# A change to a kernel

A Trainium2 kernel in raw Bass. Each change is traced through the code before it is run; then its result is given, and at the end why.

## The inputs

From the reference program:

~~~python
kernel_name = 'mk_decoder_postln_d2_seqx_r8_5cd9e2'
~~~

The reference program's inputs, by name, type and shape:

~~~text
x: float32 [32, 64, 128]
ctx_1024: float32 [32, 64, 128]
L0_attn_ln1_g: float32 [128]
L0_attn_ln1_b: float32 [128]
L0_attn_ln2_g: float32 [128]
L0_attn_ln2_b: float32 [128]
L0_attn_W1: float32 [128, 512]
L0_attn_b1: float32 [512]
L0_attn_W2: float32 [512, 128]
L0_attn_b2: float32 [128]
L0_xattn_Wq: float32 [128, 128]
L0_xattn_bq: float32 [128]
L0_xattn_Wk: float32 [128, 128]
L0_xattn_bk: float32 [128]
L0_xattn_Wv: float32 [128, 128]
L0_xattn_bv: float32 [128]
L0_xattn_Wo: float32 [128, 128]
L0_xattn_bo: float32 [128]
L0_ffn_wg: float32 [128, 8]
L0_ffn_w1: float32 [8, 128, 512]
L0_ffn_b1: float32 [8, 512]
L0_ffn_w2: float32 [8, 512, 128]
L0_ffn_b2: float32 [8, 128]
L1_attn_W_write: float32 [128, 128]
L1_attn_W_read: float32 [128, 128]
L1_attn_decay: float32 []
L1_attn_log_alpha: float32 []
L1_xattn_w: float32 [128]
L1_xattn_u: float32 [128]
L1_ffn_attention_mask: float32 [4, 1, 512, 512]
L1_ffn_position_ids: int32 [4, 512]
L1_ffn_router_w: float32 [128, 1]
L1_ffn_router_b: float32 [1]
L1_ffn_wq: float32 [128, 128]
L1_ffn_wk: float32 [128, 128]
L1_ffn_wv: float32 [128, 128]
L1_ffn_wo: float32 [128, 128]
L1_ffn_w1: float32 [128, 512]
L1_ffn_w2: float32 [512, 128]
L1_ffn_ln1: float32 [128]
L1_ffn_ln2: float32 [128]
~~~

## The kernel

This version passes the check below. Parts that the changes do not touch are left out, as marked.

~~~python
from contextlib import ExitStack
import numpy as np
import concourse.bass as bass
from concourse import mybir
F32 = mybir.dt.float32
BF16 = mybir.dt.bfloat16
I32 = mybir.dt.int32
U32 = mybir.dt.uint32
ALU = mybir.AluOpType
ACT = mybir.ActivationFunctionType
AX = mybir.AxisListType.X
B, S, D = 32, 64, 128
T = B * S
P = 128
NT = T // P
NQ = NT // 4
H, HD = 16, 8
# ... lines 18 to 20 left out
E, TOPK = 8, 2
CAP = TOPK * ((T + E - 1) // E)
CT = CAP // P
LN_EPS = 1e-5
RMS_EPS = 1e-6
NEG = -1e30
KEEP = int(0.125 * S)
# ... lines 28 to 32 left out
def constants():
# ... lines 34 to 74 left out
    at, cols = {}, []
# ... lines 76 to 80 left out
        at[name] = (n, a.shape[1])
# ... lines 82 to 85 left out
def build(nc, io):
    with ExitStack() as ctx:
        def sb(name, shape, dt=F32):
            return ctx.enter_context(nc.sbuf_tensor(name, [P] + shape, dt))
        def sem(name):
            return ctx.enter_context(nc.semaphore(name))
        x_tok = sb("x_tok", [NT, D])
        x_side = sb("x_side", [NT, D])
        work = sb("work", [NT, D])
        xT0 = sb("xT0", [T + 1])
        xT = xT0[:, 1:T + 1]
        ctxT = sb("ctxT", [T])
        q_diag = sb("q_diag", [NT, 2, P])
        k_comp = sb("k_comp", [NT, 2, S])
# ... lines 100 to 102 left out
        probs = sb("probs", [2, H * S])
# ... lines 104 to 111 left out
        mv = sb("mv", [NT, 2])
        var_e = sb("var_e", [NT])
        rstd = sb("rstd", [NT])
# ... lines 115 to 118 left out
        row_index_bf = sb("row_index_bf", [P], BF16)
        rows = sb("rows", [8, D])
        cols = sb("cols", [64])
# ... lines 122 to 132 left out
        hT_flat = hT[:, :, :, :].rearrange("p a f n -> p (a f n)")
        wcomb = sb("wcomb", [4 * P])
# ... lines 135 to 153 left out
        ROUTE = {"onehot": 0, "logits": 256, "eq": 384, "gate": 512, "tot": 640, "run": 896, "at": 1152, "m0": 1408,
                 "m1": 1424, "c": 1440, "e": 1456, "square": 1472, "twice": 1488, "plus": 1504}
        place = sb("place", [2, E * CT], I32)
# ... lines 157 to 163 stand in the diff
        choice_rows = nc.dram_tensor("choice_rows", (TOPK * T + E * CAP, D), F32, kind="Internal").ap()
        def expert_x(e):
            return q_diag[:, 2 * e:2 * e + 2].rearrange("p t g n -> p (t g) n")
        def expert_y(e):
            return probsT[:, e % 2, 0:512].rearrange("p (t d) -> p t d", d=D)
        def fetched(k, t):
            return x_side[:, t] if k == 0 else k_comp[:, t].rearrange("p g s -> p (g s)")
        with_b2 = routing[:, :].rearrange("p (t d) -> p t d", d=D)
        def route(name, n):
            return routing[:, ROUTE[name]:ROUTE[name] + n]
        sel_pad = mw1[:, 0]
        def sel(t, own=False):
# ... lines 176 to 181 left out
        def row_weights(q):
            return by_row(0, S, q)
# ... lines 184 to 199 left out
        def masked(q):
            return scratch[:, (q % 2) * 512:(q % 2 + 1) * 512]
        def values_sb(q):
            return scratch[:, 1024 + (q % 2) * 512:1024 + (q % 2 + 1) * 512]
# ... lines 204 to 207 left out
        def con_at(name):
            a, n = CONST_AT[name]
            return con[:, a:a + n]
        ident = con_at("ident")
        COL = {"bq": 0, "bk": 2, "b1": 4, "u": 8, "w": 9, "ln1": 10, "ln2": 11, "router": 12, "decay": 13,
               "log_alpha": 14, "router_b": 15, "ln1_g": 16, "ln1_b": 17, "half_alpha": 18, "log_gamma": 19, "ed": 20, "eg": 21,
               "t": 22, "t2": 23, "t3": 24, "bq_scaled": 25, "router_of": 32}
# ... lines 215 to 221 stand in the diff
        s_quad_in = [sem(f"quad_in{q}") for q in range(NQ)]
        s_q_in = [sem(f"queries_in{q}") for q in range(NQ)]
        s_w = sem("s_w")
# ... lines 225 to 227 left out
        s_dve = sem("s_dve")
# ... lines 229 to 231 left out
        def names(stage, *what):
            return {n: sem(f"{stage}_{n}") for n in what}
        class Chain:
            def __init__(self, eng, s):
                self.eng, self.s, self.n = eng, s, 0
            def mark(self, ins):
                self.n += 1
                ins.then_inc(self.s, 1)
                return self.n
            def wait(self, n):
                self.eng.wait_ge(self.s, n)
            def __call__(self, ins):
                self.wait(self.mark(ins))
# ... lines 245 to 249 left out
        att["self"]["seeded"], att["cross"]["seeded"] = sem("self_seeded"), sem("cross_seeded")
        LNS = ("stats", "rstd", "y", "yT", "yT_out")
        norm_sems = names("norm", *LNS)
# ... lines 253 to 260 stand in the diff
        s_mh, s_mhT, s_mo = (sem(n) for n in ("moe_h", "moe_hT", "moe_out"))
        s_norm1 = names("norm1", "summed", "shift")
        s_side, s_shift = sem("s_side"), sem("s_shift")
        s_kv, s_q, s_v_free, s_k_free, s_q_free = (sem(n) for n in ("s_kv", "s_q", "s_v_free", "s_k_free", "s_q_free"))
        s_oT, s_oTs, s_wo = sem("s_oT"), sem("s_oTs"), sem("s_wo")
        s_r = names("route", "logits", "chosen", "ranks", "gap", "exp", "slots", "rows", "hot", "found")
        s_moe = names("experts", "zeroed", "stored", "turned", "xT", "out")
        s_moe_in = [sem(f"moe_in{e}") for e in range(E)]
# ... lines 269 to 274 stand in the diff
        RG_B = ((0, 0), (0, 1), (1, 0), (1, 1))
        QUERY_BANKS = ((2, 3), (5, 7), (6, 7), (7, 6))
        def rows_of(rg, b):
# ... lines 278 to 283 left out
        def att_spread(pool, s, n, before=None, after=None, mult=nc.gpsimd.tensor_tensor, first=0):
            hm = con_at("head_of_row")[:, None, :, None].to_broadcast([P, 2, HG, S])
            for i in range(first, n):
                if before:
                    before(i)
                if i >= 2:
                    pool.wait_ge(s["scores"], i - 1)
# ... lines 291 to 294 left out
        def att_pe(pe, s, n, mask_lhs, mask_of, seed, have_q=None, have_v=None, beside=None, also=None, emptied=None, turned_first=(), later=None, fill=(0, 0, 0)):
            def put_mask(bk):
                nc.tensor.matmul(bank[:, bk, :], mask_lhs, mask_of(bk // 2), start=True, stop=True)
            def scores(i):
# ... lines 299 to 382 left out
        def att_dve(dve, s, n, pad, link, also=None, beside=None):
            def step(i, j):
# ... lines 385 to 389 left out
                if j is not None:
                    d, r = denom[:, j % 2], r_denom[:, j % 2]
                    sums = o_view(j)[:, :, HD]
# ... lines 393 to 434 left out
        def ln_dve(dve, s, link, head, tail, lag=8):
            summed, told = {}, {}
# ... lines 437 to 447 left out
        def rstd_of(pool, s, q, link, eps=LN_EPS):
            t = 4 * q
            pool.wait_ge(s["stats"], s["tiles"] + t + 4)
            link(nc.gpsimd.tensor_scalar(var_e[:, t:t + 4], mv[:, t:t + 4, 1], eps, None, ALU.add))
            nc.gpsimd.tensor_tensor(rstd[:, t:t + 4], var_e[:, t:t + 4], neg_half[:, t:t + 4], ALU.pow).then_inc(s["rstd"], 1)
        def ln_pool(pool, s, link, eps=LN_EPS):
            for q in range(NQ):
                rstd_of(pool, s, q, link, eps)
        def keep(bk, n):
            for _ in range(n):
                nc.tensor.matmul(bank[:, bk, :], ident_bf[:, :], mask_bf[:, 0, None, :].to_broadcast([P, 8, S]),
                                 start=True, stop=True)
        def ln_pe(pe, s, quad, src, other=None, fill=0):
            banks = s.get("banks", (6, 7))
            bk = banks[quad % len(banks)] if other is None else other
            if s["quads"] + quad >= len(banks):
                pe.wait_ge(s["yT_out"], s["quads"] + quad + 1 - len(banks))
            keep(bk, fill)
            for j in range(4):
                t = 4 * quad + j
                pe.wait_ge(s["y"], s["tiles"] + t + 1)
                last = nc.tensor.transpose(bank[:, bk, j * P:(j + 1) * P], src[:, t], ident)
            last.then_inc(s["yT"], 1)
        def ln_act(act, s, quad, other=None):
            act.wait_ge(s["yT"], s["quads"] + quad + 1)
            banks = s.get("banks", (6, 7))
            nc.scalar.copy(xT[:, quad * 512:(quad + 1) * 512],
                           bank[:, banks[quad % len(banks)] if other is None else other, :]).then_inc(s["yT_out"], 1)
        LOADS = ((rows[:, :, :], "rows"), (cols[:, 0:18], "cols"), (aw1[:, :], "L0_attn_W1"),
                 (aw2[:, :, :], "L0_attn_W2"), (wq_own, "wq_own"), (wk[:, :], "wk"), (wv[:, :], "wv"),
                 (wo[:, :], "wo"), (wg[:, :], "L0_ffn_wg"), (ctxT[:, :], "ctxT"), (mw1[:, :, :], "mw1"),
                 (mw2[:, :, :, :], "mw2"), (mb1[:, :, :], "mb1"), (mb2[:, :, :], "mb2"),
# ... lines 480 to 486 stand in the diff
        CON_FIRST = sum(CONST_AT["head_of_row"])
        @block.sync
        def _(sp):
            sp.dma_start(con[:, 0:CON_FIRST], io["const"][:, 0:CON_FIRST]).then_inc(s_con, 16)
            for q in range(NQ):
                sp.dma_start(k_comp[:, 4 * q:4 * q + 4], io["k_self"][:, 4 * q:4 * q + 4]).then_inc(s_k_in[q], 16)
                sp.dma_start(q_diag[:, 4 * q:4 * q + 4], io["q_self"][:, 4 * q:4 * q + 4]).then_inc(s_q_in[q], 16)
                sp.dma_start(v_pair[:, 8 * q:8 * q + 8], io["v_self"][:, 8 * q:8 * q + 8]).then_inc(s_quad_in[q], 16)
                if q == 1:
                    sp.dma_start(x_tok[:, :, :], io["x"]).then_inc(s_x, 16)
# ... lines 497 to 500 left out
            sp.dma_start(choice_rows[0:TOPK * T, :].rearrange("(n p) d -> p n d", p=P),
                         hT[:, 0, 0, None, 0:D].to_broadcast([P, TOPK * NT, D])).then_inc(s_moe["zeroed"], 16)
            sp.wait_ge(s_w, 16 * N_W)
            sp.wait_ge(s_x, 16)
            for q in range(NQ):
                sp.wait_ge(ln["ln4"]["y"], ln["ln4"]["tiles"] + 4 * q + 4)
                sp.dma_start(token_rows[q * 512:(q + 1) * 512, :].rearrange("(n p) d -> p n d", p=P),
                             x_tok[:, 4 * q:4 * q + 4]).then_inc(s_moe["stored"], 16)
# ... lines 509 to 522 left out
        def _(pool):
            link = Chain(pool, s_pool)
            tt, ts = nc.gpsimd.tensor_tensor, nc.gpsimd.tensor_scalar
# ... lines 526 to 582 left out
            pool.wait_ge(s_r["slots"], 1)
            for e in range(AHEAD):
                fetch(e)
            for e in range(E):
# ... lines 587 to 592 left out
                        out=choice_rows[:, :], out_offset=bass.IndirectOffsetOnAxis(ap=place[:, 1, at:at + 1], axis=0),
                        in_=expert_y(e)[:, j], in_offset=None).then_inc(s_moe_st[e % 2], 16)
# ... lines 595 to 601 stand in the diff
                r = slice(4 * q, 4 * q + 4)
                square, plus, twice = (route(n, NT)[:, r] for n in ("square", "plus", "twice"))
                link(tt(square, rstd[:, r], rstd[:, r], ALU.mult))
                link.mark(ts(plus, square, -LN_EPS, 1 + RMS_EPS, ALU.mult, ALU.add))
                link(ts(twice, square, -LN_EPS, 1 + LN_EPS / 4, ALU.mult, ALU.add))
                both = routing[:, ROUTE["twice"]:ROUTE["twice"] + 2 * NT].rearrange("p (a n) -> p a n", n=NT)
                tt(w_pos[:, 0:2, r], both[:, :, r], neg_half[:, None, r].to_broadcast([P, 2, 4]), ALU.pow).then_inc(s_sel["rms"], 1)
            def unselected(q):
                pool.wait_ge(ln["ln7"]["y"], 4 * q + 4)
                pool.wait_ge(s_sel["rms"], q + 1)
                for t in range(4 * q, 4 * q + 4):
                    last = ts(x_side[:, t], x_tok[:, t], w_pos[:, 0, t:t + 1], None, ALU.mult)
# ... lines 614 to 630 stand in the diff
                    unselected(w - NQ)
            unselected(NQ - 2)
# ... lines 633 to 639 left out
            pool.wait_ge(s["stats"], s["tiles"] + NS)
            link(ts(var_e[:, 0:NS], mv[:, 0:NS, 1], LN_EPS, None, ALU.add))
            tt(rstd[:, 0:NS], var_e[:, 0:NS], neg_half[:, 0:NS], ALU.pow).then_inc(s["rstd"], 1)
            pool.wait_ge(s_out, 16 * NQ)
            pool.wait_ge(s_slot["mask"], 1)
            for g in range(NS):
                pool.wait_ge(s["y"], s["tiles"] + g + 1)
                nc.gpsimd.indirect_dma_start(
                    out=io["out"].rearrange("p t d -> (p t) d"),
                    out_offset=bass.IndirectOffsetOnAxis(ap=out_row[:, g:g + 1], axis=0),
                    in_=slot_out[:, g], in_offset=None).then_inc(s_sel["placed"], 16)
            end_stage(pool, 1)
        @block.tensor
        def _(pe):
            mm, tr = nc.tensor.matmul, nc.tensor.transpose
            def cols4(bk, j, n=P):
                return bank[:, bk, j * n:(j + 1) * n]
# ... lines 657 to 757 left out
            def turn_out(q):
                if q >= 2:
                    pe.wait_ge(s_oTs, q - 1)
                pe.wait_ge(att["cross"]["taken"], 4 * q + 4)
# ... lines 762 to 779 left out
            turn_out(2)
            project_out(2)
# ... lines 782 to 793 stand in the diff
            oh = route("onehot", 2 * NT * E)
            mm(bank[:, 1, E:256], con_at("ones"), oh[:, 0:256 - E], start=True, stop=True).then_inc(s_r["ranks"], 1)
            mm(bank[:, 0, 0:256], con_at("earlier_row"), oh, start=True, stop=True).then_inc(s_r["ranks"], 1)
            for n in range(TOPK * NT):
                if n % 8 == 0:
                    pe.wait_ge(s_r["hot"], n // 8 + 1)
                last = mm(bank[:, 4, 0:E * 2 * CT], rank_hot[:, n], slot_hot[:, n].rearrange("p e c -> p (e c)"),
                          start=n == 0, stop=n == TOPK * NT - 1)
            last.then_inc(s_r["found"], 1)
            tr(bank[:, 3, 0:P], wcomb[:, P:2 * P], ident).then_inc(s_lin["w"], 1)
            pe.wait_ge(s_lin["w_sb"], 1)
            mm(bank[:, 2, 0:P], wcomb[:, 0:P], wcomb[:, 2 * P:3 * P], start=True, stop=True).then_inc(s_lin["w"], 1)
            pe.wait_ge(s_lin["w_sb"], 2)
            def turn_in(e):
                pe.wait_ge(s_moe_in[e], 16 * CT)
                if e >= 2:
                    pe.wait_ge(s_moe["xT"], e - 1)
# ... lines 811 to 813 left out
            def hidden(e):
                pe.wait_ge(s_moe["xT"], e + 1)
# ... lines 816 to 843 left out
            pe.wait_ge(s_moe["out"], E - 1)
            output(E - 1, lambda j: LAST_BANKS[j])
# ... lines 846 to 858 stand in the diff
                pe.wait_ge(s_sel["chosen"], 2 * q + 1)
# ... lines 860 to 870 stand in the diff
                if q >= NQ - 2:
                    pe.wait_ge(s_rec["taken"], NQ)
                    for t in range(0 if q == NQ - 2 else 4 * q, 4 * q + 4):
                        mm(bank[slot_rows(t), 1, 3 * (t // BT):3 * (t // BT) + 3], sel(t), w_pos[:, 1:4, t],
                           start=t % 2 == 0, stop=t % 2 == 1)
                for t in tiles:
# ... lines 877 to 882 stand in the diff
                    pe.wait_ge(s_lin["taken"], NQ)
                for first, n in (((0, 1), (1, 1), (2, 2)) if q == 0 else ((0, 4),)):
                    t = 4 * q + first
                    last = mm(bank[:, 2, first * 4 * KEEP:(first + n) * 4 * KEEP], seq_mask[:, min(t, 2)],
                              sel_pad[:, t * 4 * KEEP:(t + n) * 4 * KEEP], start=True, stop=True)
                last.then_inc(s_sel["half"], 1)
                pe.wait_ge(s_sel["chosen"], 2 * q + 2)
# ... lines 890 to 895 stand in the diff
                    pe.wait_ge(ln["ln6"]["yT_out"], NQ)
                for t in range(4 * q, 4 * q + 4):
                    g, at = t // BT, 4 * KEEP * (t // 2 % 4)
# ... lines 899 to 968 stand in the diff
            pe.wait_ge(s_slot["act"], 1)
            for g in range(NS):
                last = mm(bank[:, 6 + g, 0:2 * D], hT_flat[:, 256 + g * P:256 + (g + 1) * P], wqkv[:, 0:2 * D], start=True, stop=True)
# ... lines 972 to 974 left out
            gather_mask(NQ - 1).then_inc(s_sel["gathered"], 1)
# ... lines 976 to 1029 left out
        def _(act):
            link = Chain(act, s_act)
            A, cp = nc.scalar.activation, nc.scalar.copy
# ... lines 1033 to 1039 left out
            def turned1(q, other=None):
                act.wait_ge(ln["ln1"]["yT"], q + 1)
                A(xT[:, q * 512:(q + 1) * 512], bank[:, 7 if other is None else other, :], ACT.Identity, bias=col("ln1_b"),
                  scale=col("ln1_g")).then_inc(ln["ln1"]["yT_out"], 1)
# ... lines 1044 to 1088 left out
                    queries_out(3, i + 1 - LAST_TILES[1])
            def turned_out(q):
                act.wait_ge(s_oT, q + 1)
# ... lines 1092 to 1100 stand in the diff
            A(route("e", NT), route("e", NT), ACT.Exp).then_inc(s_r["exp"], 1)
            link(A(col("t"), col("decay"), ACT.Exp, scale=-1.0))
            A(col("t3"), col("log_alpha"), ACT.Exp).then_inc(s_lin["consts"], 1)
            A(col("ed"), col("w"), ACT.Exp, scale=-1.0)
            A(col("eg"), col("w"), ACT.Exp).then_inc(s_rec["rates"], 1)
            act.wait_ge(s_lin["one_plus"], 1)
            link(A(col("log_gamma"), col("t2"), ACT.Ln))
            link(nc.scalar.mul(col("log_gamma"), col("log_gamma"), -1.0))
            A(decay[:, :], con_at("decay_steps"), ACT.Exp, scale=col("log_gamma")).then_inc(s_lin["consts"], 1)
            act.wait_ge(s_lin["w"], 1)
            cp(wcomb[:, 2 * P:3 * P], bank[:, 3, 0:P]).then_inc(s_lin["w_sb"], 1)
            act.wait_ge(s_lin["w"], 2)
            cp(wcomb[:, 3 * P:4 * P], bank[:, 2, 0:P]).then_inc(s_lin["w_sb"], 1)
            def input_out(e):
# ... lines 1115 to 1117 left out
                cp(probs[:, e % 2, 0:512], bank[:, 6 + e % 2]).then_inc(s_moe["xT"], 1)
            input_out(0)
            for e in range(E):
                if e >= 2:
                    act.wait_ge(s_mo, e - 1)
                for f in range(FC):
                    act.wait_ge(s_mh, FC * e + f + 1)
                    A(hT[:, e % 2, f], bank[:, f], ACT.Relu, bias=mb1[:, e, f:f + 1]).then_inc(s_mhT, 1)
                if e + 1 < E:
                    input_out(e + 1)
            def gate(q):
                act.wait_ge(s_quad_in[q], 48)
                for t in range(4 * q, 4 * q + 4):
# ... lines 1131 to 1146 stand in the diff
                    norm_act("ln5", q)
                    ln_act(act, ln["ln5"], q)
# ... lines 1149 to 1181 stand in the diff
            act.wait_ge(s_slot["angle"], 1)
            A(slot_trig[:, :, :, :], slot_angle[:, :, :, :], ACT.Sin).then_inc(s_slot["trig"], 1)
            act.wait_ge(s_slot["pe"], 2)
            for g in range(NS):
                last = A(hT_flat[:, 512 + g * P:512 + (g + 1) * P], bank[:, 5, g * D:(g + 1) * D], ACT.Copy,
                         scale=slot_wp[:, 3 * g:3 * g + 1])
# ... lines 1188 to 1194 left out
            cp(k_comp[:, 0:NS].rearrange("p t g n -> p (t g n)"), bank[:, 7, 4 * S:]).then_inc(s_slot["keys"], 1)
            att_act(act, att["slots"], NS, False)
            act.wait_ge(s_slot["pe"], 4)
            cp(hT_flat[:, 0:256], bank[:, 7, 0:256]).then_inc(s_slot["act"], 1)
            act.wait_ge(s_slot["pe"], 6)
            cp(hT_flat[:, 256:512], bank[:, 0, 0:256]).then_inc(s_slot["act"], 1)
            act.wait_ge(s_slot["pe"], 7)
            A(hT_flat[:, 1024:2048], bank[:, 1:3, :].rearrange("p a n -> p (a n)"), ACT.Gelu_apprx_tanh).then_inc(s_slot["act"], 1)
            end_stage(act, 1)
        @block.vector
        def _(dve):
            link = Chain(dve, s_dve)
            tt, ts, stt, cp = nc.vector.tensor_tensor, nc.vector.tensor_scalar, nc.vector.scalar_tensor_tensor, nc.vector.tensor_copy
# ... lines 1208 to 1211 left out
            s1, told = ln["ln1"], {}
# ... lines 1213 to 1235 left out
            def told_quad(s, q, summed):
                tiles = range(4 * q, 4 * q + 4)
# ... lines 1238 to 1244 left out
            def sum_quad(q):
                tiles = range(4 * q, 4 * q + 4)
# ... lines 1247 to 1252 left out
            def second_norm(q, centred):
                tiles = range(4 * q, 4 * q + 4)
# ... lines 1255 to 1286 left out
            def projected(q):
                r = slice(4 * q, 4 * q + 4)
                dve.wait_ge(s_wo, q + 1)
                dve.wait_ge(s_side, NQ + q + 1)
# ... lines 1291 to 1299 stand in the diff
                return route(name, NT * E).rearrange("p (t e) -> p t e", e=E)
            def over_e(ap):
                return ap[:, :, None].to_broadcast([P, NT, E])
# ... lines 1303 to 1305 left out
            dve.wait_ge(s_r["logits"], 1)
            link(cp(route("logits", NT * E), bank[:, 0, 0:NT * E]))
            one = route("onehot", 2 * NT * E).rearrange("p (k t e) -> p k t e", k=2, e=E)
            for k in (0, 1):
# ... lines 1310 to 1318 left out
                else:
                    last.then_inc(s_r["chosen"], 1)
# ... lines 1321 to 1326 left out
            dve.wait_ge(s_r["ranks"], 1)
            link(cp(tot.rearrange("p (e n) -> p n e", e=E), bank[:, 1, 0:256].rearrange("p (n e) -> p n e", e=E)))
            link(nc.vector.tensor_tensor_scan(run, con_at("scan_carry"), tot, 0.0, ALU.mult, ALU.add))
            dve.wait_ge(s_r["ranks"], 2)
# ... lines 1331 to 1340 left out
            link(tt(by_tile(0), rank[:, :, None].to_broadcast([P, n, CT]),
                    con_at("rank_base")[:, None, :].to_broadcast([P, n, CT]), ALU.subtract))
            link(ts(inside[:, 1], inside[:, 0], 0.0, None, ALU.is_ge))
# ... lines 1344 to 1350 stand in the diff
                .then_inc(s_r["rows"], 1)
            dve.wait_ge(s_r["rows"], 1)
            for c in range(n // 8):
# ... lines 1354 to 1361 stand in the diff
            a, late, own = route("tot", E * CT), route("run", E * CT), route("at", E * CT)
            dve.wait_ge(s_r["found"], 1)
            link(ts(a, found[:, :, 1], float(P), float(-P), ALU.mult, ALU.add))
# ... lines 1365 to 1369 left out
            tt(place[:, 1], own, a, ALU.add).then_inc(s_r["slots"], 1)
            dve.wait_ge(s_lin["consts"], 1)
            link(ts(col("half_alpha"), col("t3"), 0.5, None, ALU.mult))
            ts(col("t2"), col("t"), 1.0, None, ALU.add).then_inc(s_lin["one_plus"], 1)
            dve.wait_ge(s_lin["consts"], 2)
            link(tt(decay[:, :], decay[:, :], con_at("causal"), ALU.mult))
            dve.wait_ge(s_rec["rates"], 1)
# ... lines 1377 to 1387 left out
            for e in range(E):
# ... lines 1389 to 1396 left out
                tt(expert_y(e), bank[:, 4 + e % 2].rearrange("p (t d) -> p t d", d=D),
                   mb2[:, e:e + 1].to_broadcast([P, 4, D]), ALU.add).then_inc(s_moe["out"], 1)
# ... lines 1399 to 1402 left out
            last.then_inc(s_rec["ready"], 1)
            def quad(ap, q):
                return ap[:, 4 * q:4 * q + 4]
            def told(s, q, n=None):
                if n:
                    link.wait(n)
                marks = [link.mark(nc.vector.bn_stats(stats[:, t], work[:, t])) for t in range(4 * q, 4 * q + 4)]
# ... lines 1410 to 1419 stand in the diff
                    return shift(s, q)
                if name == "ln7":
                    dve.wait_ge(s["y"], 4 * q)
                for t in range(4 * q, 4 * q + 4):
# ... lines 1424 to 1440 stand in the diff
                    dve.wait_ge(s_lin["read"], q - 1)
                tt(masked(q).rearrange("p (t n) -> p t n", n=P), bank[:, 0].rearrange("p (t n) -> p t n", n=P),
                   decay[:, None, :].to_broadcast([P, 4, P]), ALU.mult).then_inc(s_lin["masked"], 1)
            def add_reads(q):
                dve.wait_ge(s_lin["read"], q + 1)
                stt(quad(work, q), bank[:, 2].rearrange("p (t n) -> p t n", n=P), col("half_alpha"), quad(x_tok, q),
                    ALU.mult, ALU.add).then_inc(s_lin["taken"], 1)
                dve.wait_ge(s_lin["taken"], q + 1)
                told(ln["ln6"], q)
            def recurrence(q):
                a, bb = probs[:, q % 2, 0:512], probs[:, q % 2, 512:1024]
                c = ctxT[:, q * 512:(q + 1) * 512]
                if q >= 2:
                    dve.wait_ge(s_rec["tok"], q - 1)
                dve.wait_ge(s_rec["scan"], q + 1)
                n = link.mark(nc.vector.tensor_tensor_scan(bb, eg, rec_b(q, 2), 0.0, ALU.mult, ALU.add))
                dve.wait_ge(s_rec["exp_k"], q + 1)
                keys = link.mark(tt(seqs(rec_b(q, 1))[:, :, 2:S], seqs(rec_b(q, 0))[:, :, 1:S - 1], seqs(c)[:, :, 1:S - 1], ALU.mult))
                link.wait(n)
                link(tt(bb, bb, c, ALU.mult))
                link(tt(bb, bb, con_at("steps"), ALU.add))
                dve.wait_ge(s_rec["exp"], q + 1)
                tt(bb, bb, rec_b(q, 3), ALU.mult).then_inc(s_rec["mult"], 1)
                link.wait(keys)
                nc.vector.tensor_tensor_scan(a, ed, rec_b(q, 1), 0.0, ALU.mult, ALU.add).then_inc(s_rec["sum"], 1)
            spread3 = lambda a: a[:, None, :].to_broadcast([KEEP, KEEP, KEEP])
# ... lines 1467 to 1473 stand in the diff
                ts(row_facts(q)[:, KEEP:], row_best(q), row_best(q)[:, KEEP - 1:KEEP], None, ALU.is_gt).then_inc(s_sel["chosen"], 1)
            def select(q):
                dve.wait_ge(s_sel["rows"], q + 1)
                at = 16 * KEEP * q
                tt(sel_pad[:, at:at + 16 * KEEP].rearrange("p (t f c) -> p t f c", f=4, c=2 * KEEP)[:, :, 0::3, :],
# ... lines 1479 to 1512 stand in the diff
                for g in range(NS):
                    last = stt(scrap(g + 4 * (src is slot_x)), src[:, g], 1.0, src[:, g], ALU.mult, ALU.mult,
# ... lines 1515 to 1530 left out
            ts(k, k, -1.0, float(np.pi / 2), ALU.mult, ALU.add).then_inc(s_slot["angle"], 1)
# ... lines 1532 to 1657 left out
~~~

## The check

Each version is built for the chip and then run in the instruction-level simulator with its race detector on. The run must end, and the outputs must be finite and agree with the reference within bounds. A version can fail by a data race, a semaphore race, a deadlock, NaN or inf, wrong values, a read of memory that it has not written, or a refusal by the build. The simulator fills memory that was never written with NaN and refuses most reads of bytes that still belong to an earlier tile.

## Change 1, to the kernel above

~~~diff
--- before.py
+++ after.py
@@ -157,7 +157,6 @@
         inside = sb("inside", [3, TOPK * NT * CT])
         told_bf = sb("told_bf", [TOPK * NT, CT, 2], BF16)
         room_bf = sb("room_bf", [TOPK * NT, E], BF16)
-        rank_row = sb("rank_row", [TOPK * NT], BF16)
         rank_hot = scratch[:, :].bitcast(BF16).rearrange("p (n r) -> p n r", r=P)
         slot_hot = probs[:, 0].bitcast(BF16).rearrange("p (n e c) -> p n e c", e=E, c=2 * CT)
         token_rows = nc.dram_tensor("token_rows", (T, D), F32, kind="Internal").ap()
@@ -215,7 +214,9 @@
         def col(name, n=1):
             return cols[:, COL[name]:COL[name] + n]
         bank = ctx.enter_context(nc.psum_tensor("bank", [P, 8, 512], F32))
-        row_bank, told_bank = bank[0:KEEP, 6, 0:S], bank[:, 7, 0:S]
+        told_bank = bank[:, 7, 0:S]
+        def row_bank(q):
+            return bank[0:KEEP, 7, S * (1 + q % 2):S * (2 + q % 2)]
         s_con = sem("s_con")
         s_x = sem("s_x")
         s_k_in = [sem(f"keys_in{q}") for q in range(NQ)]
@@ -253,8 +254,8 @@
         ln = {s: {**norm_sems, "tiles": NT * i, "quads": NQ * i}
               for i, s in enumerate(("ln1", "ln3", "ln4", "ln5", "ln8"))}
         ln["ln2"] = {**names("norm2", "stats", "rstd"), "tiles": 0, "quads": 0}
-        for s in ("ln6", "ln7"):
-            ln[s] = {**names(s, *LNS), "tiles": 0, "quads": 0}
+        ln["ln6"] = {**names("ln6", *LNS[:-1]), "tiles": 0, "quads": 0}
+        ln["ln7"] = {**names("ln7", *LNS), "tiles": 0, "quads": 0}
         ln["ln1"]["banks"] = ln["ln3"]["banks"] = (7,)
         ln["ln5"]["banks"], ln["ln6"]["banks"], ln["ln7"]["banks"] = (3,), (4,), (5,)
         s_h, s_hT, s_o = (sem(n) for n in ("ffn_h", "ffn_hT", "ffn_out"))
@@ -269,6 +270,7 @@
         s_moe_st = [sem(f"moe_placed{i}") for i in (0, 1)]
         s_lin = names("lin", "w", "w_sb", "consts", "one_plus", "scores", "masked", "v", "v_sb", "read", "taken", "gated", "added")
         s_rec = names("rec", "ready", "rates", "exp", "mult", "sum", "tok", "taken", "scan", "exp_k")
+        ln["ln6"]["yT_out"] = s_rec["exp"]
         s_sel = names("sel", "rms", "weights", "chosen", "rows", "sel", "half", "half_sb", "gathered", "unselected", "placed")
         s_slot = names("slot", "squares", "rms", "hn", "pe", "act", "angle", "trig", "rope", "keys", "values", "mask", "written", "seeded")
         block = ctx.enter_context(nc.Block())
@@ -480,7 +482,7 @@
                  (wcomb[:, 0:2 * P], "w_read_write"), (seq_mask[:, :, :], "seq_mask"), (pos_i[:, :], "pos"),
                  (fqkv[:, :], "fqkv"), (fwo[:, :], "L1_ffn_wo"), (fw1[:, :], "L1_ffn_w1"), (fw2[:, :, :], "fw2"))
         N_W = len(LOADS) + 1
-        SHIFTS = [("ln5", 2), ("ln7", 0), ("ln5", 3), ("ln7", 1), ("ln7", 2)]
+        SHIFTS = [("ln4", 0), ("ln4", 1), ("ln5", 2), ("ln7", 0), ("ln5", 3), ("ln7", 1)]
         LAST_BANKS = (5, 6, 7, 4)
         LAST_TILES = (6, 7, 8)
         AHEAD = 4
@@ -595,7 +597,7 @@
                 if e + AHEAD < E:
                     fetch(e + AHEAD)
             def add_first(q):
-                pool.wait_ge(s_lin["gated"], q - 1)
+                pool.wait_ge(s_lin["gated"], q + 1)
                 side = x_side[:, 4 * q:4 * q + 4]
                 tt(side, side, x_tok[:, 4 * q:4 * q + 4], ALU.add).then_inc(s_lin["added"], 1)
             def rms_of_all(q):
@@ -614,17 +616,15 @@
                 last.then_inc(s_sel["unselected"], 1)
             rstd_of(pool, ln["ln5"], 0, link)
             for w in range(NQ + 2):
-                if w == 1:
-                    rstd_of(pool, ln["ln6"], 0, link, LN_EPS / 4)
+                if 1 <= w <= NQ:
+                    rstd_of(pool, ln["ln6"], w - 1, link, LN_EPS / 4)
+                if w >= 2:
+                    rstd_of(pool, ln["ln7"], w - 2, link)
                 if w + 1 < NQ:
                     rstd_of(pool, ln["ln5"], w + 1, link)
                 if w < 2:
                     add_first(w + 2)
-                q = w - 1
-                if 1 <= q < NQ:
-                    rstd_of(pool, ln["ln6"], q, link, LN_EPS / 4)
                 if w >= 2:
-                    rstd_of(pool, ln["ln7"], w - 2, link)
                     pool.wait_ge(ln["ln7"]["rstd"], w - 1)
                     rms_of_all(w - 2)
                 if w >= NQ:
@@ -782,12 +782,13 @@
             turn_out(3)
             project_out(3)
             for q in range(NQ):
-                ln_pe(pe, ln["ln4"], q, x_tok)
+                ln_pe(pe, ln["ln4"], q, x_tok, fill=(0, 1, 3, 3)[q])
                 if q == 0:
                     pe.wait_ge(s_oTs, NQ)
                 else:
                     logits(q - 1)
-            mm(bank[:, 1, 0:E], con_at("ones"), xT0[:, 0:1].to_broadcast([P, E]), start=True, stop=True)
+                if q == 2:
+                    mm(bank[:, 1, 0:E], con_at("ones"), xT0[:, 0:1].to_broadcast([P, E]), start=True, stop=True)
             logits(NQ - 1).then_inc(s_r["logits"], 1)
             keep(2, 12)
             pe.wait_ge(s_r["chosen"], 1)
@@ -846,13 +847,12 @@
             keep(3, 40)
             pe.wait_ge(s_quad_in[0], 48)
             def weights(q):
-                if q >= 1:
-                    pe.wait_ge(s_sel["chosen"], 2 * q)
-                keep(6, 3)
+                if q >= 2:
+                    pe.wait_ge(s_sel["chosen"], 2 * q - 2)
                 pe.wait_ge(ln["ln7"]["yT_out"], q + 1)
                 at = COL["router_of"] + KEEP - 1
                 for j in range(KEEP):
-                    last = mm(row_bank, cols[:, at - j:at - j + KEEP], xT[:, q * 512 + j * S:q * 512 + (j + 1) * S],
+                    last = mm(row_bank(q), cols[:, at - j:at - j + KEEP], xT[:, q * 512 + j * S:q * 512 + (j + 1) * S],
                               start=j == 0, stop=j == KEEP - 1)
                 last.then_inc(s_sel["weights"], 1)
             def spread_places(q):
@@ -860,11 +860,10 @@
                 if q >= 1:
                     pe.wait_ge(s_sel["sel"], q)
                 mm(told_bank, con_at("ones")[0:KEEP], row_slots(q), start=True, stop=True).then_inc(s_sel["rows"], 1)
-            def gather(q):
+            def gather_rows(q):
                 pe.wait_ge(s_sel["sel"], q + 1)
                 pe.wait_ge(s_sel["rms"], q + 1)
                 tiles = range(4 * q, 4 * q + 4)
-                g = q // 2
                 def slot_rows(t):
                     at = 4 * KEEP * (t // 2 % 4)
                     return slice(at, at + 4 * KEEP)
@@ -877,6 +876,8 @@
                     at = 2 * KEEP * t
                     last = mm(bank[:, 0, at:at + 2 * KEEP], x_tok[:, t], sel(t, True), start=True, stop=True)
                 last.then_inc(s_sel["gathered"], 1)
+            def gather_facts(q):
+                g = q // 2
                 if q >= 1:
                     pe.wait_ge(s_sel["half_sb"], q)
                 else:
@@ -890,6 +891,9 @@
                 at = FACTS_AT + 2 * KEEP * g
                 mm(bank[64 * (q % 2):64 * (q % 2) + 64, 3, at:at + 2 * KEEP], con_at("row_slots")[0:KEEP], row_facts(q),
                    start=True, stop=True).then_inc(s_sel["gathered"], 1)
+            def gather(q):
+                gather_rows(q)
+                gather_facts(q)
             def gather_mask(q):
                 pe.wait_ge(s_sel["half_sb"], q + 1)
                 if q == 0:
@@ -899,70 +903,74 @@
                     last = mm(bank[at:at + 4 * KEEP, 4, 4 * KEEP * g:4 * KEEP * (g + 1)],
                               half_sb(q)[:, (t % 4) * 4 * KEEP:(t % 4 + 1) * 4 * KEEP], sel(t), start=t % 2 == 0, stop=t % 2 == 1)
                 return last
-            for w in range(NQ + 3):
-                q = w - 3
-                if q >= 0:
-                    weights(q)
-                q = w - 2
-                if 0 <= q < NQ:
-                    if q == 3:
-                        gather_mask(0)
-                        gather(1)
-                    if q >= 1:
-                        pe.wait_ge(s_rec["taken"], q)
-                    mm(bank[:, 5], ident, x_tok[:, 4 * q:4 * q + 4].rearrange("p t d -> p (t d)"), start=True, stop=True)
-                    keep(0, 2 if q < 3 else 0)
-                    pe.wait_ge(s_rec["mult"], q + 1)
-                    for j in range(4):
-                        at = 512 + j * P
-                        mm(cols4(5, j), probs[:, q % 2, at:at + P], ident, start=False, stop=True, skip_group_check=True)
-                q = w
-                if q < NQ:
-                    ln_pe(pe, ln["ln5"], q, x_tok, fill=10 if q == 0 else 3)
-                q = w - 2
-                if 0 <= q < NQ:
-                    pe.wait_ge(s_rec["sum"], q + 1)
-                    for j in range(4):
-                        last = mm(cols4(5, j), probs[:, q % 2, j * P:(j + 1) * P], ident, start=False, stop=True, skip_group_check=True)
-                    last.then_inc(s_rec["tok"], 1)
-                    if q == 3:
-                        spread_places(2)
-                        gather(2)
-                        gather_mask(1)
-                q = w
-                if q < NQ:
-                    if q >= 1:
-                        pe.wait_ge(s_lin["masked"], q)
-                        pe.wait_ge(s_lin["v_sb"], q)
-                    keep(0, 2)
-                    pe.wait_ge(ln["ln5"]["yT_out"], ln["ln5"]["quads"] + q + 1)
-                    for j in range(4):
-                        at = (4 * q + j) * P
-                        last = mm(cols4(0, j), xT0[:, at:at + P], xT[:, at:at + P], start=True, stop=True)
-                    last.then_inc(s_lin["scores"], 1)
-                    for j in range(4):
-                        at = (4 * q + j) * P
-                        last = mm(cols4(1, j), xT[:, at:at + P], wcomb[:, 3 * P:4 * P], start=True, stop=True)
-                    last.then_inc(s_lin["v"], 1)
-                if w >= 3 and w != 5:
-                    spread_places(w - 3)
-                q = w
-                if q < NQ:
-                    if q >= 1:
-                        pe.wait_ge(s_lin["taken"], q)
-                    keep(2, 1)
-                    pe.wait_ge(s_lin["masked"], q + 1)
-                    pe.wait_ge(s_lin["v_sb"], q + 1)
-                    for j in range(4):
-                        last = mm(cols4(2, j), masked(q)[:, j * P:(j + 1) * P], values_sb(q)[:, j * P:(j + 1) * P],
-                                  start=True, stop=True)
-                    last.then_inc(s_lin["read"], 1)
+            def sums(q, fill):
+                if q >= 1:
+                    pe.wait_ge(s_rec["taken"], q)
+                keep(6, fill)
+                mm(bank[:, 6], ident, x_tok[:, 4 * q:4 * q + 4].rearrange("p t d -> p (t d)"), start=True, stop=True)
+                pe.wait_ge(s_rec["mult"], q + 1)
+                for j in range(4):
+                    at = 512 + j * P
+                    mm(cols4(6, j), probs[:, q % 2, at:at + P], ident, start=False, stop=True, skip_group_check=True)
+                pe.wait_ge(s_rec["sum"], q + 1)
+                for j in range(4):
+                    last = mm(cols4(6, j), probs[:, q % 2, j * P:(j + 1) * P], ident, start=False, stop=True, skip_group_check=True)
+                last.then_inc(s_rec["tok"], 1)
+            def scores_values(q):
+                if q >= 1:
+                    pe.wait_ge(s_lin["masked"], q)
+                    pe.wait_ge(s_lin["v_sb"], q)
+                keep(0, 2)
+                pe.wait_ge(ln["ln5"]["yT_out"], ln["ln5"]["quads"] + q + 1)
+                for j in range(4):
+                    at = (4 * q + j) * P
+                    last = mm(cols4(0, j), xT0[:, at:at + P], xT[:, at:at + P], start=True, stop=True)
+                last.then_inc(s_lin["scores"], 1)
+                for j in range(4):
+                    at = (4 * q + j) * P
+                    last = mm(cols4(1, j), xT[:, at:at + P], wcomb[:, 3 * P:4 * P], start=True, stop=True)
+                last.then_inc(s_lin["v"], 1)
+            def reads(q):
+                if q >= 1:
+                    pe.wait_ge(s_lin["taken"], q)
+                keep(2, 1)
+                pe.wait_ge(s_lin["masked"], q + 1)
+                pe.wait_ge(s_lin["v_sb"], q + 1)
+                for j in range(4):
+                    last = mm(cols4(2, j), masked(q)[:, j * P:(j + 1) * P], values_sb(q)[:, j * P:(j + 1) * P],
+                              start=True, stop=True)
+                last.then_inc(s_lin["read"], 1)
+            for w in range(NQ + 2):
+                if w < NQ:
+                    ln_pe(pe, ln["ln5"], w, x_tok, fill=10 if w == 0 else 3)
+                if w == NQ + 1:
+                    weights(2)
+                if w >= 2:
+                    sums(w - 2, (10, 3, 6, 2)[w - 2])
+                if w < NQ:
+                    scores_values(w)
+                if w in (3, 4):
+                    weights(w - 3)
+                if w < NQ:
+                    reads(w)
                 if 1 <= w <= NQ:
-                    ln_pe(pe, ln["ln6"], w - 1, x_tok, fill=4)
+                    ln_pe(pe, ln["ln6"], w - 1, x_tok, fill=1)
+                if w == 3:
+                    spread_places(0)
                 if w == NQ:
                     gather(0)
-                if 2 <= w <= NQ + 1:
-                    ln_pe(pe, ln["ln7"], w - 2, x_tok, fill=4)
+                if w == NQ + 1:
+                    spread_places(1)
+                    gather_mask(0)
+                    gather(1)
+                    spread_places(2)
+                    gather_rows(2)
+                if w >= 2:
+                    ln_pe(pe, ln["ln7"], w - 2, x_tok, fill=2 if w <= NQ else 0)
+            gather_facts(2)
+            gather_mask(1)
+            weights(3)
+            spread_places(3)
             gather(NQ - 1)
             gather_mask(NQ - 2)
             keep(6, 3)
@@ -1092,9 +1100,18 @@
                 if q >= 2:
                     act.wait_ge(s_wo, q - 1)
                 cp(masked(q), bank[:, q % 2]).then_inc(s_oTs, 1)
+            def norm_act(name, q):
+                if (name, q) in SHIFTS:
+                    act.wait_ge(s_shift, SHIFTS.index((name, q)) + 1)
+                    for t in range(4 * q, 4 * q + 4):
+                        A(x_tok[:, t], work[:, t], ACT.Identity, bias=var_e[:, t:t + 1], scale=rstd[:, t:t + 1])\
+                            .then_inc(ln[name]["y"], 1)
             att_act(act, att["cross"], NT, True, lambda: turned_out(0), late_queries_out, mask="window")
-            for q in range(1, NQ):
-                turned_out(q)
+            turned_out(1)
+            turned_out(2)
+            norm_act("ln4", 0)
+            turned_out(3)
+            norm_act("ln4", 1)
             for q in range(NQ):
                 ln_act(act, ln["ln4"], q)
             act.wait_ge(s_r["gap"], 1)
@@ -1131,16 +1148,17 @@
                     A(fetched(0, t), fetched(0, t), ACT.Copy, scale=route("m0", NT)[:, t:t + 1])
                     last = A(fetched(1, t), fetched(1, t), ACT.Copy, scale=route("m1", NT)[:, t:t + 1])
                 last.then_inc(s_lin["gated"], 1)
+            def gate_second(q):
+                act.wait_ge(s_quad_in[q], 48)
+                for t in range(4 * q, 4 * q + 4):
+                    last = A(fetched(1, t), fetched(1, t), ACT.Copy, scale=route("m1", NT)[:, t:t + 1])
+                last.then_inc(s_lin["gated"], 1)
             def half_out(q):
                 act.wait_ge(s_sel["half"], q + 1)
                 cp(half_sb(q), bank[:, 2, 0:P]).then_inc(s_sel["half_sb"], 1)
-            def norm_act(name, q):
-                if (name, q) in SHIFTS:
-                    act.wait_ge(s_shift, SHIFTS.index((name, q)) + 1)
-                    for t in range(4 * q, 4 * q + 4):
-                        A(x_tok[:, t], work[:, t], ACT.Identity, bias=var_e[:, t:t + 1], scale=rstd[:, t:t + 1])\
-                            .then_inc(ln[name]["y"], 1)
             act.wait_ge(s_r["slots"], 1)
+            gate_second(0)
+            gate_second(1)
             for w in range(NQ + 2):
                 q = w
                 if q < NQ:
@@ -1149,33 +1167,33 @@
                 q = w - 2
                 if q >= 0:
                     act.wait_ge(s_rec["tok"], q + 1)
-                    cp(work[:, 4 * q:4 * q + 4].rearrange("p t d -> p (t d)"), bank[:, 5]).then_inc(s_rec["taken"], 1)
+                    cp(work[:, 4 * q:4 * q + 4].rearrange("p t d -> p (t d)"), bank[:, 6]).then_inc(s_rec["taken"], 1)
                 q = w
                 if q < NQ:
                     act.wait_ge(s_lin["v"], q + 1)
                     if q >= 2:
                         act.wait_ge(s_lin["read"], q - 1)
                     cp(values_sb(q), bank[:, 1]).then_inc(s_lin["v_sb"], 1)
-                if w < 2:
-                    gate(w + 2)
+                if w == 0:
+                    gate(2)
                 q = w - 1
                 if 0 <= q < NQ:
-                    ln_act(act, ln["ln6"], q)
-                    k = xT[:, q * 512:(q + 1) * 512]
-                    act.wait_ge(ln["ln6"]["yT_out"], q + 1)
+                    k = bank[:, 4]
+                    act.wait_ge(ln["ln6"]["yT"], q + 1)
                     act.wait_ge(s_rec["ready"], 1)
                     if q >= 2:
                         act.wait_ge(s_rec["sum"], q - 1)
                     A(seqs(rec_b(q, 2))[:, :, 2:S], seqs(k)[:, :, 1:S - 1], ACT.Exp, scale=-1.0).then_inc(s_rec["scan"], 1)
                     A(rec_b(q, 0), k, ACT.Exp).then_inc(s_rec["exp_k"], 1)
                     A(rec_b(q, 3), k, ACT.Exp, bias=col("u")).then_inc(s_rec["exp"], 1)
+                if w == 1:
+                    gate(3)
                 if w >= NQ:
                     half_out(w - NQ)
-                if w == NQ + 1:
-                    half_out(2)
                 if w >= 2:
                     norm_act("ln7", w - 2)
                     ln_act(act, ln["ln7"], w - 2)
+            half_out(2)
             act.wait_ge(s_sel["gathered"], 2 * NQ - 1)
             cp(hT_flat[:, 256:512], bank[:, 0, 0:NS * P]).then_inc(s_slot["act"], 1)
             half_out(NQ - 1)
@@ -1291,9 +1309,17 @@
                 n = link.mark(tt(work[:, r], bank[:, 2 + q].rearrange("p (t n) -> p t n", n=P), x_side[:, r], ALU.add))
                 told_quad(ln["ln4"], q, [n] * 4)
             att_dve(dve, att["cross"], NT, True, link, last_norms, beside=lambda: projected(0))
+            def shift(s, q):
+                r = slice(4 * q, 4 * q + 4)
+                dve.wait_ge(s["rstd"], s["quads"] + q + 1)
+                stt(var_e[:, r], mv[:, r, 0], -1.0, rstd[:, r], ALU.mult, ALU.mult).then_inc(s_shift, 1)
             for q in range(1, NQ + 1):
                 if q < NQ:
                     projected(q)
+                if q <= 2:
+                    shift(ln["ln4"], q - 1)
+                    continue
+                dve.wait_ge(ln["ln4"]["y"], ln["ln4"]["tiles"] + 8)
                 for t in range(4 * q - 4, 4 * q):
                     ln_apply(dve, ln["ln4"], t, x_tok[:, t]).then_inc(ln["ln4"]["y"], 1)
             def v3(name):
@@ -1344,7 +1370,6 @@
             link(stt(inside[:, 1], inside[:, 0], float(P), inside[:, 1], ALU.is_lt, ALU.mult))
             link(tt(inside[:, 2], inside[:, 0], inside[:, 1], ALU.mult))
             link(nc.vector.tensor_reduce(route("at", n), by_tile(2), AX, ALU.add))
-            cp(rank_row[:, :], route("at", n))
             cp(room_bf[:, :, :].rearrange("p n e -> p (n e)"), ok)
             ts(told_bf[:, :, :, 0], by_tile(1), con_at("row"), None, ALU.mult)
             tt(told_bf[:, :, :, 1], by_tile(1), con_at("tile_from_1")[:, :, None].to_broadcast([P, n, CT]), ALU.mult)\
@@ -1354,8 +1379,9 @@
                 r = slice(8 * c, 8 * c + 8)
                 tt(slot_hot[:, r], room_bf[:, r, :, None].to_broadcast([P, 8, E, 2 * CT]),
                    told_bf[:, r].rearrange("p n j c -> p n (j c)")[:, :, None, :].to_broadcast([P, 8, E, 2 * CT]), ALU.mult)
-                tt(rank_hot[:, r], row_index_bf[:, None, :].to_broadcast([P, 8, P]),
-                   rank_row[:, r, None].to_broadcast([P, 8, P]), ALU.is_equal).then_inc(s_r["hot"], 1)
+                for i in range(8 * c, 8 * c + 8):
+                    last = ts(rank_hot[:, i], row_index_bf[:, :], route("at", n)[:, i:i + 1], None, ALU.is_equal)
+                last.then_inc(s_r["hot"], 1)
             link(nc.vector.tensor_reduce(valid, v_ok, AX, ALU.add))
             link(tt(route("m0", n), route("m0", n), valid, ALU.mult))
             found = bank[:, 4, 0:E * 2 * CT].rearrange("p (s c) -> p s c", c=2)
@@ -1410,10 +1436,6 @@
                 for t in range(4 * q, 4 * q + 4):
                     link.wait(marks[t % 4])
                     nc.vector.bn_aggr(mv[:, t], stats[:, t]).then_inc(s["stats"], 1)
-            def shift(s, q):
-                r = slice(4 * q, 4 * q + 4)
-                dve.wait_ge(s["rstd"], s["quads"] + q + 1)
-                stt(var_e[:, r], mv[:, r, 0], -1.0, rstd[:, r], ALU.mult, ALU.mult).then_inc(s_shift, 1)
             def norm(name, q):
                 s = ln[name]
                 if (name, q) in SHIFTS:
@@ -1424,17 +1446,16 @@
                     ln_apply(dve, s, t, x_tok[:, t]).then_inc(s["y"], 1)
             def experts_sum(q):
                 dve.wait_ge(s_quad_in[q], 48)
+                second = quad(k_comp, q).rearrange("p t g s -> p t (g s)")
                 if q < 2:
-                    r = range(4 * q, 4 * q + 4)
-                    m = [link.mark(stt(work[:, t], fetched(0, t), route("m0", NT)[:, t:t + 1], x_tok[:, t], ALU.mult, ALU.add))
-                         for t in r]
-                    m = [(link.wait(m[t % 4]), link.mark(stt(work[:, t], fetched(1, t), route("m1", NT)[:, t:t + 1], work[:, t],
-                                                             ALU.mult, ALU.add)))[1] for t in r]
-                    return told(ln["ln5"], q, m[-1])
+                    for t in range(4 * q, 4 * q + 4):
+                        n = link.mark(stt(work[:, t], fetched(0, t), route("m0", NT)[:, t:t + 1], x_tok[:, t], ALU.mult, ALU.add))
+                    dve.wait_ge(s_lin["gated"], q + 1)
+                    link.wait(n)
+                    return told(ln["ln5"], q, link.mark(tt(quad(work, q), quad(work, q), second, ALU.add)))
                 dve.wait_ge(s_lin["added"], q - 1)
-                dve.wait_ge(s_lin["gated"], q - 1)
-                told(ln["ln5"], q, link.mark(tt(quad(work, q), quad(x_side, q), quad(k_comp, q).rearrange("p t g s -> p t (g s)"),
-                                                ALU.add)))
+                dve.wait_ge(s_lin["gated"], q + 1)
+                told(ln["ln5"], q, link.mark(tt(quad(work, q), quad(x_side, q), second, ALU.add)))
             def mask_scores(q):
                 dve.wait_ge(s_lin["scores"], q + 1)
                 if q >= 2:
@@ -1467,7 +1488,7 @@
             def choose(q):
                 split = lambda a: a.rearrange("p (j k) -> p j k", k=KEEP)
                 dve.wait_ge(s_sel["weights"], q + 1)
-                link(ts(row_weights(q), row_bank, col("router_b")[0:KEEP], None, ALU.add))
+                link(ts(row_weights(q), row_bank(q), col("router_b")[0:KEEP], None, ALU.add))
                 link(nc.vector.max(row_best(q), row_weights(q)))
                 link(nc.vector.max_index(row_at(q), row_best(q), row_weights(q)))
                 tt(split(row_slots(q)), spread3(row_at(q)), split(con_at("row_slots")[0:KEEP]), ALU.mult).then_inc(s_sel["chosen"], 1)
@@ -1479,34 +1500,42 @@
                    told_bank.rearrange("p (t f c) -> p t f c", f=2, c=2 * KEEP),
                    con_at("own_pos")[:, None, None, :].to_broadcast([P, 2, 2, 2 * KEEP]), ALU.is_equal).then_inc(s_sel["sel"], 1)
             experts_sum(0)
-            for w in range(NQ + 3):
-                if w == NQ + 2:
-                    nc.vector.memset(hT_flat[:, 3072:4096], 0.0)
+            for w in range(NQ + 2):
                 if w < 2:
                     norm("ln5", w)
                 if w == 1:
                     add_reads(0)
-                if w + 1 < NQ:
+                if w < 2:
                     experts_sum(w + 1)
-                if 2 <= w < NQ:
+                if w in (2, 3):
                     norm("ln5", w)
-                if 2 <= w < NQ + 2:
+                if w >= 2:
                     recurrence(w - 2)
-                if w >= 3:
-                    choose(w - 3)
                 if 2 <= w <= NQ:
                     add_reads(w - 1)
-                if 2 <= w < NQ + 2:
+                if w == NQ + 1:
+                    choose(1)
+                    select(1)
+                if w >= 2:
                     dve.wait_ge(s_rec["taken"], w - 1)
                     told(ln["ln7"], w - 2)
                 if w < NQ:
                     mask_scores(w)
                 if 1 <= w <= NQ:
                     norm("ln6", w - 1)
-                if w >= 3:
-                    select(w - 3)
-                if 2 <= w < NQ + 2:
+                if w == 2:
+                    experts_sum(3)
+                if w == NQ + 1:
+                    choose(2)
+                    select(2)
+                if w >= 2:
                     norm("ln7", w - 2)
+                if w == 3:
+                    choose(0)
+                    select(0)
+            nc.vector.memset(hT_flat[:, 3072:4096], 0.0)
+            choose(3)
+            select(3)
             dve.wait_ge(s_sel["gathered"], 2 * NQ - 1)
             link(cp(slot_wp[:, 0:3 * NS], bank[:, 1, 0:3 * NS]))
             def squares_of(src):
~~~

### Trace

1. Hunks in order.
- `rank_row` is removed. `row_bank(q)` moves from bank 6 to bank 7, columns 64-127 or 128-191, beside `told_bank` at 0-63.
- `ln["ln6"]["yT_out"]` becomes `s_rec["exp"]`. `SHIFTS` gains ln4 quads 0, 1 and drops ln7 quad 2.
- Pool: `add_first` waits `gated` q+1; rstd calls are reordered.
- PE: ln4 fills; the zero matmul into bank 1 moves to q == 2; `weights` waits `chosen` 2q-2; `gather` is split; the window loop is rewritten, with sums in bank 6.
- ACT: ln4 quads 0, 1 are normalised here; `gate_second`; exponentials read bank 4 directly.
- DVE: ln4 shifts; `rank_hot` is built by `ts`; `experts_sum` uses `gated`; the loop is reordered.

2. Do the ln4 shifts deadlock? DVE q=1 runs `projected(1)` (`s_wo` 2, fed by `turned_out(1)`), then shift 1. ACT runs `turned_out(2)`, waits `s_shift` 1, then `turned_out(3)`. DVE q=2 needs `s_wo` 3, already fed, and gives shift 2. DVE q=3 needs `s_wo` 4, fed by `turned_out(3)`. It then waits `y` at 32+8=40, met by ACT's eight increments. That wait also separates ACT's increments from DVE's on `y`. ACT's reads of `work` and `var_e` precede later rewrites through it.

3. Does `s_shift` keep list order? DVE issues ln4 0, ln4 1, ln5 2 (w=2), ln7 0 (end of w=2), ln5 3 (w=3), ln7 1: values 1 to 6, exactly `SHIFTS`. ln7 2 is now applied on DVE after `dve.wait_ge(s["y"], 4 * q)` = 8, which ACT supplied.

4. PE ln4 fills: q=1 issues `keep(7,1)` after the `yT_out` wait for 8, and after quad 0's transposes, which needed ACT's y. ACT had finished attention and DVE had passed it, so bank 7 is idle. The zero matmul into bank 1 at q=2 follows `pe.wait_ge(s_oTs, NQ)` from q=0, and is still before `logits` 1. Column `xT0[:, 0:1]` is unchanged.

5. `rank_hot`: `route("at", n)[:, i:i + 1]` is a fp32 [P,1] scalar, a legal DVE operand. The reduction producing it is inside `link`, so its completion is waited for. The last of eight `ts` increments `hot`, while `slot_hot` came earlier on the same in-order engine. The count stays one per group of eight.

6. Gating: ACT increments `gated` for quads 0, 1, 2, 3 in order: `gate_second(0)`, `gate_second(1)`, `gate(2)` at w=0, `gate(3)` at w=1. `experts_sum(0)` waits 1. Pool `add_first(2)` waits 3, `add_first(3)` waits 4. ACT w=1 reaches `gate(3)` after ln6 quad 0; Pool gives ln6 rstd 0 before `add_first(3)`. No cycle. Sum order is m0 part plus x, then m1 part, so values agree.

7. ln6 without `xT`: ACT reads `bank[:, 4]` three times, and the last read increments `exp`. `ln_pe` for quad q≥1 waits `exp` ≥ q before its `keep(4,1)`, and `gather_mask(0)` waits 4. ScalarE is strict FIFO, so the last increment covers the earlier reads. ln7's `xT` writes follow `yT`, which PE issues after `scores_values` of that quad and of the next.

8. Pool order against DVE. w=1: ln6 0 (from `add_reads(0)`), ln5 2 (from `experts_sum(2)`). w=2: ln6 1, ln7 0, ln5 3; DVE issues `experts_sum(3)` before `norm("ln7", 0)`, and Pool gives ln7 rstd 0 first. w=4: ln6 3, ln7 2. w=5: ln7 3. Every wait has an earlier supplier.

9. PE window, w=3: `weights(0)` needs ln7 `yT_out` 1, from w=2. `reads(3)` needs DVE's `mask_scores(3)`, before `choose(0)`. `spread_places(0)` waits for `choose(0)`; `select(0)` then reads `told_bank`. w=4: `gather(0)` has `sel` 1, rms 1, `taken` 4. w=5: `weights(2)`, `sums(3)`, `spread_places(1)`, `gather_mask(0)`, `gather(1)`, `spread_places(2)`, `gather_rows(2)`, `ln_pe(ln7,3)`. DVE w=5: `recurrence(3)`, `choose(1)`, `select(1)`, `told`, `choose(2)`, `select(2)`, `norm ln7 3`. They interleave, and ACT's `half_out(1)` follows `gather(1)`. No hang appears. After the loop `half_out(2)` meets `gather_facts(2)`, and `gathered` reaches 7 at `gather_rows(3)`.

10. Bank 7 now holds rows and told together. Are all PE writes apart from DVE reads there? `weights(1)` (w=4) against `select(0)`: PE has passed `s_rec["mult"]` 3 in `sums(2)`, issued by DVE after `select(0)`. Ordered. `spread_places(q)` follows `chosen` of that quad, which follows the row read. Ordered. `weights(3)` against `select(2)`: `gather_rows(2)` waited `sel` 3. Ordered.

11. `weights(2)` against `choose(1)` remains. PE at w=5 waits `chosen` 2 and ln7 `yT_out` 3, then writes `row_bank(0)`, bank 7 partitions 0 to KEEP-1. DVE's `choose(1)` waits only `weights` ≥ 2, met by PE at w=4, and reads `row_bank(1)`: the same bank, same quadrant. Does `recurrence(3)` ahead of it order the pair? Its waits are `tok` 2, `scan` 4, `exp_k` 4 and `exp` 4. ACT signals the last three in w=4 before the ln7 quad 2 copy that releases `weights(2)`. None implies `weights(2)` has finished. In reverse, `weights(2)` waits `chosen` 2 only, not 3. So neither order is enforced.

12. Bytes differ: columns 64-127 against 128-191, and `first_mm` clears only bits, so values survive. The Trainium skill's PSUM page, however, says a TensorE write and a VectorE read in one bank and quadrant collide even at disjoint columns, and that guarding must be by bank and quadrant. The old version used bank 6 for rows with `chosen` ≥ 2q, which excluded this pair. The time gap is likely a few operations of `recurrence(3)`, which is not a guarantee.

13. Sums in bank 6: `sums(q)` waits `taken` q before its keep, and ACT reads bank 6 before `taken`. ln7 has bank 5 alone. `x_tok` of quad q was awaited by the ln6 transposes. Sound.

14. Weighing: deadlock, values and unwritten reads close. The one open place is step 11, an unordered PE write and DVE read in bank 7, quadrant 0, possible rather than certain to overlap in time. The forecast is a bank conflict report; if only bytes or actual overlap count, the version would pass.

Verdict before the run: it fails with a data race (chance of passing: 48 in 100).

### Result

The version failed with a data race.

~~~text
PsumBankConflict: PSUM bank conflict (core 0): DVE READ(bank) and the earlier PE WRITE(bank) both use PSUM bank 7, partitions 0-31, and nothing orders them: the earlier instruction is PE instruction #1748 and engine DVE is only synchronized with PE instructions through #1726.
Prior Instruction I-2943 :  PE Matmult out=[dt.float32@bank_set+3648:[[4096, 8], [1, 64]]] in=[dt.float32@xT0_set+1473:[[2049, 128], [1, 64]], dt.float32@cols_set+32:[[64, 128], [1, 8]]] start_tensor_calc=False stop_tensor_calc=True tile_size=(128, 32) tile_position=(0, 0)  update:S[sel_weights]++1
Current Instruction I-5193 : DVE TensorScalarPtr wait:S[sel_weights]>=2 out=[dt.float32@routing_set+64:[[2048, 8], [1, 64]]] in=[dt.float32@bank_set+3712:[[4096, 8], [1, 64]], dt.float32@cols_set+15:[[64, 8], [1, 1]]] op0=AluOpType.add reverse0=False op1=AluOpType.bypass reverse1=False apply_transpose=False is_tensor_scalar_addr=False is_scalar_tensor_tensor=False is_tensor_tensor_scan=False negate_second_output=False  update:S[s_dve]++1
~~~

## Trying a fix

Step 11 found this. PE #1748 is the last matmul of `weights(2)` (bank+3648, xT0+1473); I-5193 is the read in `choose(1)` (bank+3712), waiting only for `sel_weights` 2. The changed threshold `2 * q - 2` leaves `choose(1)` uncovered; `2 * q` covers it.

~~~diff
--- before.py
+++ after.py
@@ -848,6 +848,6 @@
             pe.wait_ge(s_quad_in[0], 48)
             def weights(q):
-                if q >= 2:
-                    pe.wait_ge(s_sel["chosen"], 2 * q - 2)
+                if q >= 1:
+                    pe.wait_ge(s_sel["chosen"], 2 * q)
                 pe.wait_ge(ln["ln7"]["yT_out"], q + 1)
                 at = COL["router_of"] + KEEP - 1
~~~

`weights(2)` now waits for `chosen` 4, which follows the row read of `choose(1)`. DVE gets there on `exp` 4, `tok` 2 and `weights` 2, all supplied before PE's w=5, so no cycle appears. The waits for 2 and 6 are already met when `weights(1)` and `weights(3)` come. The main risk is a second fault further on, in the reordered window or the slot stage. Chance of passing: 77 in 100.

The patched version passed the check.

The run confirms that `chosen` 4 before `weights(2)` closes the pair and that no deadlock or second fault follows; the patched version was not run on a chip. The patch cures the fault. `chosen` 3 would do, since `choose(1)` gives it after its row read. Given up is the overlap of `weights(2)` with `choose(1)` that two row ranges were to allow. The waits at q=1 and q=3 add no order.

## Why change 1 failed

The deciding rule is bank × quadrant, from the Trainium skill's PSUM page and the message: a TensorE write and a VectorE read there need an order, and disjoint columns do not help. The old kernel used one row bank, with `chosen` ≥ 2q before each rewrite, so `choose(1)` was over before `weights(2)`.

On a chip, an actual overlap would raise `PSUM_COLLISION` and mostly corrupt the read. Whether they overlap there is not run.

The trace in hindsight. Step 11 decided it, and step 12 gave both column ranges; the message bears them out. The doubt in step 14, whether only bytes or actual overlap count, is settled: the checker reports the bank pair for lack of ordering, at disjoint columns. Step 12's "likely a few operations" for the time gap was a guess and is not settled. The trace named no second fault, and the patched version, which differs only in the wait of `weights`, ran to the end with none.

To carry over. When a double-buffered PSUM region is placed as two column ranges of one bank and the producer's wait is relaxed by one turn, check every early TensorE write against the previous turn's accesses by VectorE or ScalarE, by bank and quadrant, not by columns.
